# A change to a kernel

A Trainium2 kernel in raw Bass. Each change is traced through the code before it is run; then its result is given, and at the end why.

## The inputs

From the reference program:

~~~python
kernel_name = 'mk_conv_preact_d4_conv_nchw384_r4_a704d7'
~~~

The reference program's inputs, by name, type and shape:

~~~text
x: float32 [16, 96, 16, 16]
L0_conv_qkv_w: float32 [288, 96]
L0_conv_qkv_b: float32 [288]
L0_conv_proj_w: float32 [96, 96]
L0_conv_proj_b: float32 [96]
L0_conv_rpb_table: float32 [225, 12]
L0_conv_rel_index: int32 [64, 64]
L1_conv_w_qkv: float32 [96, 1152]
L1_conv_w_out: float32 [384, 96]
L1_conv_b_out: float32 [96]
L1_conv_pos_emb: float32 [15, 15]
L2_conv_w_dw: float32 [96, 1, 3, 3]
L2_conv_w_pw: float32 [96, 96, 1, 1]
L3_conv_q_w: float32 [96, 96]
L3_conv_q_gamma: float32 [96]
L3_conv_q_beta: float32 [96]
L3_conv_q_mean: float32 [96]
L3_conv_q_var: float32 [96]
L3_conv_k_w: float32 [96, 96]
L3_conv_k_gamma: float32 [96]
L3_conv_k_beta: float32 [96]
L3_conv_k_mean: float32 [96]
L3_conv_k_var: float32 [96]
L3_conv_v_w: float32 [96, 96]
L3_conv_v_gamma: float32 [96]
L3_conv_v_beta: float32 [96]
L3_conv_v_mean: float32 [96]
L3_conv_v_var: float32 [96]
L3_conv_p_w: float32 [96, 96]
L3_conv_p_gamma: float32 [96]
L3_conv_p_beta: float32 [96]
L3_conv_p_mean: float32 [96]
L3_conv_p_var: float32 [96]
~~~

## The kernel

This version passes the check below. Parts that the changes do not touch are left out, as marked.

~~~python
from contextlib import ExitStack
import numpy as np
import concourse.bass as bass
from concourse import mybir
F32 = mybir.dt.float32
BF16 = mybir.dt.bfloat16
I32 = mybir.dt.int32
ALU = mybir.AluOpType
ACT = mybir.ActivationFunctionType
AX = mybir.AxisListType
B, C, SIDE = 16, 96, 16
T = SIDE * SIDE
WIN, WT, NW = 8, 64, 4
HEADS, NP, NU, NH = 12, 3, 2, 2
GROUP = 3
EPS = 1e-5
NEG = -1e30
ROUND = 12582912.0
REL = (2 * WIN - 1) ** 2
PE_TAPS = 4
BIAS_KEYS = 14
REL_ROWS = 8
REL_LO = 128
HD0, HD1 = C // HEADS, 32
INNER = HEADS * HD1
PAIR_COLS = 2 * WT
CONSTS = {}
# ... lines 28 to 32 left out
N_CONST = _at
N_FIRST = CONSTS["group_mean"][1]
# ... lines 35 to 37 left out
    def put(name, value, rows=128):
        a, b = CONSTS[name]
        c[:rows, a:b] = value
# ... lines 41 to 64 left out
    def __init__(self, n, hd):
        self.n, self.hd = n, hd
        self.wide = hd == HD1
        self.slots = 1 if self.wide else NP
        self.plan = [("qk", 0, 3), ("qk", 1, 3), ("v", 0, 2), ("qk", 2, 3), ("v", 1, 2)] if self.wide else \
            [("q", 0, 3), ("k", 0, 2), ("v", 0, 2)]
        self.qk_uses = 3 if self.wide else 2
        self.v_uses = 2 if self.wide else 1
    def qk_indices(self):
        return [i for i, use in enumerate(self.plan) if use[0] != "v"]
    def v_index(self, j):
        return [i for i, use in enumerate(self.plan) if use[0] == "v"][j if self.wide else 0]
    def rank(self, i):
        return sum((use[0] == "v") == (self.plan[i][0] == "v") for use in self.plan[:i])
class AttentionSems:
    def __init__(self, sem, n):
# ... lines 81 to 94 left out
        self.divided = sem(f"l{n}_divided")
        self.turned = sem(f"l{n}_turned")
        self.heads_sb = sem(f"l{n}_heads_sb")
        self.out_ready = sem(f"l{n}_out_ready")
        self.y_ready = sem(f"l{n}_y_ready")
        self.residual = sem(f"l{n}_residual")
def build(nc, a, out):
    ctx = ExitStack()
    with ctx:
        ctx.enter_context(nc.allow_non_contiguous_dma(reason="small weights and tables, loaded once"))
        def sb(name, shape, dt=F32):
            return ctx.enter_context(nc.sbuf_tensor(name, shape, dt))
        def sem(name):
            return ctx.enter_context(nc.semaphore(name))
        bank = [ctx.enter_context(nc.psum_tensor(f"bank{i}", [128, 512], F32)) for i in range(8)]
        ps_scores = bank[0:2]
        ps_probsT = bank[2:4]
        ps_heads = bank[4]
        ps_qkv = bank[5:7]
        ps_mix = bank[7]
        x = sb("x", [C, B * T])
        cst = sb("cst", [128, N_CONST])
        def const(name, rows=128):
            lo, hi = CONSTS[name]
            return cst[0:rows, lo:hi]
# ... lines 120 to 156 left out
        bn_b = sb("bn_b", [C, 4])
        ident_b = sb("ident_b", [C, C], BF16)
        stats = sb("stats", [C, 6 * B])
        gn_sq = sb("gn_sq", [C, B])
# ... lines 161 to 187 left out
        count3 = [sb(f"count3_{i}", [C, 3, 2 * T], I32) for i in range(2)]
        qkv3 = [sb(f"qkv3_{i}", [C, 3, 2 * T], BF16) for i in range(2)]
        count_a = sb("count_a", [C, 2 * T], I32)
        kvT = sb("kvT", [128, 2, 4, C], BF16)
        kv = sb("kv", [C, 2, C])
        kv_parts = sb("kv_parts", [C, 2, 2, C], BF16)
        spike_a = sb("spike_a", [128, 2 * T], BF16)
# ... lines 195 to 225 left out
        gn_step = sem("gn_step")
        gn_pe = sem("gn_pe")
# ... lines 228 to 230 left out
        N_X = len(x_in)
        def wait(eng, s, v):
            if not (isinstance(v, int) and v <= 0):
                return eng.wait_ge(s, v)
        def x_of(s, n=1):
            return x[:, bass.ds(s * T, n * T)]
        def image(ap):
            return ap.rearrange("c (y x) -> c y x", x=SIDE)
        def by_window(ap):
            return ap.rearrange("c (w t) -> c w t", w=NW)
        def x_in_of(L, s):
            return (x_turned if L.wide else x)[:, bass.ds(s * T, T)]
        def image_of_windows(ap):
            return ap.rearrange("c (b y x) -> c y b x", b=2, x=WIN)
        def windows_of_image(ap):
            return ap.rearrange("c (y b x) -> c b y x", b=2, x=WIN)
        def shifted_pieces(image_like, turned):
            half = WIN // 2
            rolled = turned.rearrange("c (b y x) -> c b y x", b=2, x=WIN)
            pieces = []
            for rows, rows_rolled in ((slice(half, SIDE), slice(0, SIDE - half)), (slice(0, half), slice(SIDE - half, SIDE))):
                lines = image_like.rearrange("c (y x) -> c y x", x=SIDE)[:, rows]
                quarters = lines.rearrange("c y (b x) -> c y b x", x=half)
                pieces.append((lines[:, :, half:half + WIN], rolled[:, 0, rows_rolled]))
                pieces.append((quarters[:, :, 0:4:3], rolled[:, 1, rows_rolled].rearrange("c y (b x) -> c y b x", x=half)))
            return pieces
        block = ctx.enter_context(nc.Block())
        def sp_loads(sp):
# ... lines 259 to 270 left out
            for i in range(WIN):
                src = bass.AP(tensor=flipped.tensor, offset=flipped.offset + i * (2 * WIN - 1),
                              ap=[[1, WIN], [2 * WIN - 1, WIN], [1, WIN]])
                sp.dma_start(pos[i * WIN:(i + 1) * WIN, :].rearrange("q (y x) -> q y x", x=WIN), src).then_inc(pos_in, 16)
# ... lines 275 to 278 left out
        def p0_loads():
            yield p0_raw[:, :], a["L0_conv_proj_w"]
            yield p0_b[:, :], a["L0_conv_proj_b"].unsqueeze(1)
            yield cst[:, N_FIRST:], a["consts"][:, N_FIRST:]
        def small_loads():
            lo = CONSTS["ident"][0]
            yield small_ident[:, :], a["consts"][0:REL_ROWS, lo:lo + REL_ROWS]
            yield rel_of_row[:, :], a["consts"][0:REL_LO, CONSTS["rows"][0]:CONSTS["rows"][1]]
        def table_loads():
            yield table[:, 0, :], a["L0_conv_rpb_table"][0:REL_LO]
            yield table[0:REL - REL_LO, 1, :], a["L0_conv_rpb_table"][REL_LO:REL]
        def w0_loads():
            yield w0_raw[:, :, 0:C], a["L0_conv_qkv_w"].rearrange("(t o) i -> o t i", o=C)
            yield w0_raw[:, :, C:], a["L0_conv_qkv_b"].rearrange("(t o) -> o t", o=C).unsqueeze(2)
        def late_loads():
            yield w1[0:C, :], a["L1_conv_w_qkv"]
            yield p1[:, :, :], a["L1_conv_w_out"].rearrange("(p r) c -> r p c", p=NP)
            yield p1_b[:, :], a["L1_conv_b_out"].unsqueeze(1)
            yield dw[:, :], a["L2_conv_w_dw"].rearrange("c a y x -> c (a y x)")
            yield pw_raw[:, :], a["L2_conv_w_pw"].rearrange("o i y x -> o (i y x)")
            for j, name in enumerate("qkvp"):
                yield w3_raw[:, j, 0:C], a[f"L3_conv_{name}_w"]
                for i, what in enumerate(("gamma", "beta", "mean", "var")):
                    yield bn[:, i, j:j + 1], a[f"L3_conv_{name}_{what}"].unsqueeze(1)
# ... lines 303 to 306 left out
        def _(act):
            for dst, src in small_loads():
                act.dma_start(dst, src).then_inc(small_in, 16)
        done = {}
        TABLE_STEPS = 2 * 5
# ... lines 312 to 316 left out
        ZEROED_FIRST = len(zero_first) + 2
        ZEROED = ZEROED_FIRST + len(zero_next) + 2 * NH
        ZEROED_WIDE = len(zero_wide) + 2 * NH
        ZEROED_PADS = ZEROED_WIDE + len(zero_late) + 1
        ZEROED_LATE = ZEROED_PADS + len(pad)
        def pool_ones(v, hd, signal):
            for t in v:
                for h in range(NH):
                    nc.gpsimd.memset(t[h * WT:(h + 1) * WT, :, :, h * (hd + 1) + hd], 1.0).then_inc(signal, 1)
        def pool_prepare(pool):
# ... lines 327 to 333 left out
            def step(ins):
                nonlocal n
                n += 1
                ins.then_inc(table_split, 1)
                pool.wait_ge(table_split, n)
# ... lines 339 to 363 left out
            pool.wait_ge(zeroed_late, ZEROED_PADS)
        count = [0]
        def prep(ins):
            count[0] += 1
            ins.then_inc(dve_prep, 1)
            nc.vector.wait_ge(dve_prep, count[0])
        REL_COLS = WT * WT // REL_ROWS
        def by_key(cols):
            return cols.rearrange("r (g q) -> r g q", q=WT)
        def first_stats(dve, i):
            dve.wait_ge(x_in[i], 16)
            dve_stats(dve, 0, i * (B // N_X), B // N_X)
        def dve_prepare(dve):
# ... lines 377 to 380 left out
            step(nc.vector.tensor_copy(small_ident_b[:, :], small_ident[:, :]))
            done["rel_rows"] = count[0]
            def compare(i):
                of = slice(2 * i * WIN, 2 * (i + 1) * WIN)
                dve.wait_ge(rel_copied, 2 * i + 2)
                for t in range(2):
                    step(nc.vector.tensor_scalar(by_key(onehot[:, t, :])[:, :, of], by_key(rel_all)[:, :, of], rel_of_row[:, t:t + 1],
                                                 None, ALU.is_equal))
# ... lines 389 to 395 left out
            compare(3)
            done["onehot"] = count[0]
            first_stats(dve, 2)
            first_stats(dve, 3)
            for i, k0_ in enumerate(range(0, WT // 2, BIAS_KEYS)):
                n = min(BIAS_KEYS, WT // 2 - k0_)
                dve.wait_ge(bias_ready, i + 1)
                step(nc.vector.tensor_reduce(bias_half[:, :, k0_:k0_ + n], bank[2 + i][:, 0:n * 3 * HEADS].rearrange(
                    "q (k part g) -> q g k part", k=n, part=3), AX.X, ALU.add))
            done["bias_half"] = count[0]
            for h in range(2):
                step(nc.vector.tensor_copy(bias0[h * WT:(h + 1) * WT, :, h * 32:(h + 1) * 32], bias_half[h * WT:(h + 1) * WT, :, :]))
        def act_prepare(act):
# ... lines 409 to 411 left out
            for i in range(REL_ROWS):
                act.wait_ge(rel_spread, i + 1)
                nc.scalar.copy(by_half[:, :, :, i * WIN:(i + 1) * WIN],
                               bank[i % 3][:, :].rearrange("r (q h k) -> r h k q", h=2, k=WT // 2)).then_inc(rel_copied, 1)
            act.wait_ge(w0_turned, 1)
            for u in range(NU):
                nc.scalar.copy(
                    w0T[0:C + 1, 0:256].rearrange("c (t u r) -> c u t r", t=2, u=NU)[:, u, :, 0:48].rearrange("c t (p e) -> c t p e", p=NP),
                    bank[3][0:C + 1, 0:2 * C].rearrange("c (t p u e) -> c u t p e", t=2, p=NP, u=NU)[:, u]).then_inc(w0_copied, 1)
            nc.scalar.copy(w0T[0:C + 1, 256:], bank[3][0:C + 1, 2 * C:3 * C]).then_inc(w0_copied, 1)
        def act_bias(act):
            act.wait_ge(dve_prep, done["bias_half"])
            for h in range(2):
                nc.scalar.copy(bias0[h * WT:(h + 1) * WT, :, (1 - h) * 32:(2 - h) * 32],
                               bias_half[(1 - h) * WT:(2 - h) * WT, :, :]).then_inc(bias_copied, 1)
        def pe_prepare(pe):
            pe.wait_ge(dve_prep, done["rel_rows"])
            for i in range(REL_ROWS):
                wait(pe, rel_copied, i - 2)
                nc.tensor.matmul(bank[i % 3][:, :], small_ident_b[:, i:i + 1].broadcast_to([REL_ROWS, 128]), rel_rows_b,
                                 start=True, stop=True).then_inc(rel_spread, 1)
            pe.wait_ge(w0_in, W0_IN)
            pe.wait_ge(const_in, 16)
            for t in range(3):
                last = nc.tensor.transpose(bank[3][0:C + 1, t * C:(t + 1) * C], w0_raw[:, t, :], ident[0:C, 0:C])
            last.then_inc(w0_turned, 1)
        def pe_bias(pe):
# ... lines 439 to 441 left out
            for i, k0_ in enumerate(range(0, WT // 2, BIAS_KEYS)):
                if i == 1:
                    pe.wait_ge(w0_copied, NU + 1)
                for k in range(k0_, min(k0_ + BIAS_KEYS, WT // 2)):
                    for t, n in ((0, REL_LO), (1, REL - REL_LO)):
                        last = nc.tensor.matmul(bank[2 + i][:, (k - k0_) * 3 * HEADS:(k - k0_ + 1) * 3 * HEADS],
                                                onehot[0:n, t, k * 128:(k + 1) * 128], table_parts[0:n, t, :, :],
                                                start=(t == 0), stop=(t == 1))
                last.then_inc(bias_ready, 1)
        def pe_pos(pe):
            pe.wait_ge(pos_in, 16 * WIN)
            pe.wait_ge(p0_in, P0_IN)
            for j in range(2):
                both = const("perm", WT)[:, j * 128:(j + 1) * 128]
                for xb in range(j + 1):
                    def columns(ap, b):
                        return ap if j == 0 else ap.rearrange("q (y b x) -> q y b x", b=2, x=4)[:, :, b, :]
                    nc.tensor.matmul(columns(ps_mix[:, j * WT:(j + 1) * WT], xb), both, columns(pos[:, :], xb ^ 1),
                                     start=True, stop=True)
            return nc.tensor.transpose(ps_mix[0:C, 2 * WT:2 * WT + C], p0_raw[:, :], ident[0:C, 0:C])
        def dve_pos(dve):
            dve.wait_ge(weights_ready, 1)
            dve.wait_ge(p0_in, P0_IN)
            prep(nc.vector.tensor_tensor(bias1[:, :, :], ps_mix[:, 0:2 * WT].rearrange("p (j k) -> p j k", j=2),
                                         const("masks").rearrange("p (j k) -> p j k", j=2), ALU.add))
            prep(nc.vector.tensor_copy(p0T[0:C, :], ps_mix[0:C, 2 * WT:2 * WT + C]))
            done["pos"] = count[0]
        def pe_weights(pe, what):
            if what == "pos":
                last = pe_pos(pe)
            elif what == "w3":
                pe.wait_ge(dve_prep, done["w3_raw"])
                for j in range(4):
                    last = nc.tensor.transpose(ps_mix[0:C + 1, j * C:(j + 1) * C], w3_raw[:, j, :], ident[0:C, 0:C])
            elif what == "pw":
                pe.wait_ge(dve_prep, done["pw_abs"])
                last = nc.tensor.matmul(ps_mix[0:C, 0:1], ones[0:C, 0:C], pw_abs[:, :], start=True, stop=True)
            elif what == "pwT":
                pe.wait_ge(dve_prep, done["pw_u"])
                last = nc.tensor.transpose(ps_mix[0:C, 0:C], pw_u[:, :], ident[0:C, 0:C])
            last.then_inc(weights_ready, 1)
        def dve_weights_in(dve, what):
            step = prep
            if what == "pw":
                dve.wait_ge(late_in, LATE_IN)
                step(nc.vector.tensor_reduce(pw_abs[:, :], pw_raw[:, :], AX.X, ALU.add, apply_absolute_value=True))
                done["pw_abs"] = count[0]
            elif what == "w3":
                dve.wait_ge(pool_prep, 2)
# ... lines 491 to 496 left out
                step(nc.vector.tensor_copy(w3_raw[:, 3, C:], bn_b[:, 3:4]))
                done["w3_raw"] = count[0]
            elif what == "pwT":
                step(nc.vector.tensor_reduce(q_mean[:, 0:1], dw[:, :], AX.X, ALU.add, apply_absolute_value=True))
# ... lines 501 to 508 left out
        def dve_weights_out(dve, what):
# ... lines 510 to 512 left out
            elif what == "w3":
                dve.wait_ge(weights_ready, 3)
                step(nc.vector.tensor_copy(w3_rest[:, 1, :], ps_mix[0:C + 1, 0:4 * C]))
                done["w3"] = count[0]
            elif what == "pw":
                dve.wait_ge(weights_ready, 2)
                step(nc.vector.tensor_scalar(q_mean[:, 2:3], ps_mix[0:C, 0:1], 1.0 / (C * C), 1e-5, ALU.mult, ALU.max))
                done["pw"] = count[0]
                step(nc.vector.reciprocal(q_mean[:, 3:4], q_mean[:, 2:3]))
                step(nc.vector.tensor_scalar(pw_u[:, :], pw_raw[:, :], q_mean[:, 3:4], ROUND, ALU.mult, ALU.add))
# ... lines 523 to 526 left out
                step(nc.vector.tensor_scalar(pw_u[:, :], pw_u[:, :], q_mean[:, 2:3], None, ALU.mult))
                done["pw_u"] = count[0]
            elif what == "bn":
                w3 = w3_rest[:, 1, :]
# ... lines 531 to 536 left out
            elif what == "pwT":
                dve.wait_ge(weights_ready, 4)
                step(nc.vector.tensor_copy(pwT[:, :], ps_mix[0:C, 0:C]))
                done["pwT"] = count[0]
        def pool_weights(pool, what):
            if what == "pos":
                for i, t in enumerate(pad):
                    nc.gpsimd.memset(t[:, :, :, :], 0.0).then_inc(zeroed_late, 1)
                    pool.wait_ge(zeroed_late, ZEROED_PADS + i + 1)
            if what == "pw":
                pool.wait_ge(late_in, LATE_IN)
                nc.gpsimd.tensor_scalar(bn_t[:, :], bn[:, 3, :], EPS, None, ALU.add).then_inc(pool_prep, 1)
                pool.wait_ge(pool_prep, 1)
                nc.gpsimd.tensor_tensor(bn_r[:, :], bn_t[:, :], const("minus_half", C).broadcast_to([C, 4]),
                                        ALU.pow).then_inc(pool_prep, 1)
        def act_weights(act, what):
            if what == "pwT":
                act.wait_ge(dve_prep, done["pwT"])
                for t in range(PE_TAPS):
                    tap = 9 - PE_TAPS + t
                    nc.scalar.activation(tapT[:, t, :], pwT[:, :], ACT.Copy, scale=dw_u[:, tap:tap + 1]).then_inc(taps_copied, 1)
        STEPS, STEPS_IN = 7, 4
        SPAN = T // 2
        HB = B // 2
        def gn_count(layer, half):
            return layer * 2 + half + 1
        def dve_stats(dve, layer, s, n=1):
            for j in range(n):
                nc.vector.bn_stats(stats[:, bass.ds((s + j) * 6, 6)], (x_turned if layer == 1 else x)[:, bass.ds((s + j) * T, T)]).then_inc(stat, 1)
        def gn_stepper(dve, n):
            def step(ins):
                nonlocal n
                n += 1
                ins.then_inc(gn_step, 1)
                dve.wait_ge(gn_step, n)
            return step
        def dve_norm_in(dve, layer, half):
            step = gn_stepper(dve, (gn_count(layer, half) - 1) * STEPS)
            dve.wait_ge(stat, layer * B + (half + 1) * HB)
            of = slice(half * HB, (half + 1) * HB)
            pairs = slice(half * B, (half + 1) * B)
            mean, m2 = (stats[:, :].rearrange("c (n k) -> c k n", k=3)[:, k, pairs] for k in (1, 2))
            sides = stats[:, :].rearrange("c (b e k) -> c e k b", e=2, k=3)
            step(nc.vector.tensor_tensor(gn_in[:, 0:HB], sides[:, 0, 1, of], sides[:, 1, 1, of], ALU.add))
            step(nc.vector.tensor_tensor(gn_sq[:, :], mean, mean, ALU.mult))
            step(nc.vector.scalar_tensor_tensor(gn_sum[:, :], gn_sq[:, :], float(SPAN), m2, ALU.mult, ALU.add))
            both = gn_sum[:, :].rearrange("c (b e) -> c e b", e=2)
            step(nc.vector.tensor_tensor(gn_in[:, HB:2 * HB], both[:, 0, :], both[:, 1, :], ALU.add))
        def dve_norm_out(dve, layer, half):
            step = gn_stepper(dve, (gn_count(layer, half) - 1) * STEPS + STEPS_IN)
            of = slice(half * HB, (half + 1) * HB)
            dve.wait_ge(gn_pe, gn_count(layer, half))
            step(nc.vector.tensor_scalar(gn_negmean[:, of], ps_mix[0:C, 0:HB], -float(SPAN), None, ALU.mult))
            step(nc.vector.tensor_tensor(gn_m2[:, :], gn_negmean[:, of], gn_negmean[:, of], ALU.mult))
            step(nc.vector.scalar_tensor_tensor(gn_veps[:, :], ps_mix[0:C, HB:2 * HB], EPS, gn_m2[:, :], ALU.add, ALU.subtract))
        def pool_group_norm(pool, layer, half):
            n = gn_count(layer, half)
            of = slice(half * HB, (half + 1) * HB)
            pool.wait_ge(gn_step, n * STEPS)
            nc.gpsimd.tensor_tensor(gn_rstd[:, of], gn_veps[:, :], const("minus_half", C).broadcast_to([C, HB]),
                                    ALU.pow).then_inc(gn_done, 1)
            pool.wait_ge(gn_done, 2 * n - 1)
            nc.gpsimd.tensor_tensor(gn_shift[:, of], gn_negmean[:, of], gn_rstd[:, of], ALU.mult).then_inc(gn_done, 1)
        def gn_ready(eng, layer, half):
            eng.wait_ge(gn_done, 2 * gn_count(layer, half))
        def pe_group_norm(pe, layer, half):
            pe.wait_ge(gn_step, (gn_count(layer, half) - 1) * STEPS + STEPS_IN)
            nc.tensor.matmul(ps_mix[0:C, 0:2 * HB], const("group_mean", C), gn_in[:, :], start=True, stop=True).then_inc(gn_pe, 1)
        def bank_of(L, parity, i):
            b = (i + parity * len(L.plan)) % 2
            before = sum(L.plan[j][2] for j in range(i) if (j + parity * len(L.plan)) % 2 == b)
            return b, before
        def evacs(L, parity):
            tot = [0, 0]
            for i, use in enumerate(L.plan):
                tot[(i + parity * len(L.plan)) % 2] += use[2]
            return tot
        def evac_before(L, s, parity, b):
            both = evacs(L, 0)[b] + evacs(L, 1)[b]
            if isinstance(s, int):
                return s // 2 * both + (evacs(L, 0)[b] if s % 2 else 0)
            return s.pair * both + (evacs(L, 0)[b] if parity else 0)
        class Sample:
            def __init__(self, pair, parity):
                self.pair, self.parity = pair, parity
            def __add__(self, n):
                return self.pair * 2 + (self.parity + n)
            __radd__ = __add__
            def __mul__(self, n):
                return self.pair * (2 * n) + self.parity * n
            __rmul__ = __mul__
            def shift(self, n):
                return Sample(self.pair + (self.parity + n) // 2, (self.parity + n) % 2)
        def first_of(L, s):
            return L.wide and isinstance(s, int) and s == 0
        def moved(s, n):
            return s + n if isinstance(s, int) else s.shift(n)
        def parity(s):
            return s % 2 if isinstance(s, int) else s.parity
        def win_count(s, w):
            return s * NW + (w + 1)
        def pair_count(s, j):
            return s * 2 + (j + 1)
        def evac_sem(L, par, i):
            return (L.s.evac_a, L.s.evac_b)[bank_of(L, par, i)[0]]
        def evacuated(eng, L, s, i):
            par = parity(s)
            b, before = bank_of(L, par, i)
            eng.wait_ge(evac_sem(L, par, i), evac_before(L, s, par, b) + before + L.plan[i][2])
        def pe_qkv(pe, L, s, i0, i1):
# ... lines 647 to 649 left out
            for i in range(i0, i1):
# ... lines 651 to 659 left out
                if kind != "v":
                    w = w1 if L.wide else w0T
                    for half in {"q": (0,), "k": (1,), "qk": (0, 1)}[kind]:
                        col = half * (INNER if L.wide else 128) + j * 128
                        last = nc.tensor.matmul(o[:, half * T:(half + 1) * T], w[:, col:col + 128], xn[par][:, :],
                                                start=True, stop=True)
                    last.then_inc(L.s.qk_ready, 1)
# ... lines 667 to 670 left out
                for at_, w in enumerate(windows):
                    for h in range(NH):
                        last = nc.tensor.matmul(o[h * WT:(h + 1) * WT, at_ * n:(at_ + 1) * n], xn[par][:, w * WT:(w + 1) * WT],
                                                w_v[:, h], start=True, stop=True)
                last.then_inc(L.s.v_ready, 1)
        def pe_scores(pe, L, s, j):
# ... lines 677 to 685 left out
            for p in range(NP):
                for c in range(2):
                    w = 2 * j + c
                    for u in range(NU):
                        rows = slice(u * 64, (u + 1) * 64)
                        q = (q1 if L.wide else q0)[par][rows, p, w * WT:(w + 1) * WT]
                        k = k1[par][rows, p, w, :, :] if L.wide else k0[par][rows, w, :, :]
                        one = nc.tensor.matmul(ps_scores[u][c * WT:(c + 1) * WT, p * 128:(p + 1) * 128], q, k,
                                               start=True, stop=True)
                        if p == NP - 1 and c == 1:
                            one.then_inc(L.s.scores_ready, 1)
        def pe_transpose(pe, L, s, w):
            pe.wait_ge(L.s.shifted, win_count(s, w))
            wait(pe, L.s.probsT_sb, win_count(s, w - 2))
            for p in range(NP):
                last = nc.tensor.transpose(ps_probsT[w % 2][:, p * 128:(p + 1) * 128], probs[w][:, 2 * p:2 * p + 2, :], ident)
            last.then_inc(L.s.transposed, 1)
        def pe_values(pe, L, s, j):
# ... lines 704 to 713 left out
            for g in range(NP * NU):
                p, u = g // NU, g % NU
                for c in range(2):
                    at_ = (0 if L.wide else j * NP * NU * n) + g * n
                    v = (v1 if L.wide else v0)[par][:, 2 * j + c, g, :]
                    last = nc.tensor.matmul(ps_heads[c * WT:(c + 1) * WT, at_:at_ + n],
                                            probsT[2 * j + u][:, p * 128 + c * WT:p * 128 + (c + 1) * WT], v,
                                            start=True, stop=True)
            last.then_inc(L.s.pv_done, 1)
        def head_count(L, s, j):
            return pair_count(s, j) if L.wide else s + 1
        def heads_before(L, s, j, n):
            return pair_count(s, j - n) if L.wide else s + (1 - n)
        def head_buffer(L, s, j):
            return headsN[j if L.wide else parity(s)]
        def pe_turn(pe, L, s, j):
# ... lines 730 to 738 left out
            for p in range(NP if L.wide else 2):
                last = nc.tensor.transpose(ps_mix[0:rows, p * 128:(p + 1) * 128],
                                           head_buffer(L, s, j)[:, p * rows:(p + 1) * rows], ident)
            last.then_inc(L.s.turned, 1)
        def pe_out(pe, L, s):
            last_of = isinstance(s, int) and s == B - 1
            turned = moved(s, 1) if L.wide and not last_of else s
            pe.wait_ge(L.s.heads_sb, head_count(L, turned, 1 if turned is s else 0))
            if last_of and not L.wide:
                pe.wait_ge(L1.s.heads_sb, head_count(L1, 0, 0))
            wait(pe, L.s.y_ready, s * 1)
            o = ps_mix[0:C, 0:T]
            if L.wide:
                for p in range(NP):
                    last = nc.tensor.matmul(o, p1[:, p, :], heads1[parity(s)][:, p, :], start=(p == 0), stop=(p == NP - 1))
            else:
                last = nc.tensor.matmul(o, p0T[:, :], image_of_windows(heads0[parity(s)][:, :]), start=True, stop=True)
            last.then_inc(L.s.out_ready, 1)
        NORMS = [(layer, half) for layer in range(4) for half in range(2)]
        def pe_mix(pe, job, read):
            L, s = read
            wait(pe, L.s.y_ready, s + 1)
            if job in NORMS:
                pe_group_norm(pe, *job)
            elif job != "bn":
                pe_weights(pe, job)
        def act_norm(act, L, s):
            gn_ready(act, L.n, 0 if isinstance(s, int) and s < HB else 1)
            if isinstance(s, int) and s < 2 and L.n:
                act.wait_ge(L0.s.v_ready, (B - 1 + s) * L0.v_uses)
            wait(act, L.s.v_ready, s * L.v_uses - L.v_uses)
            src = x_in_of(L, s) if L.wide else windows_of_image(x_in_of(L, s))
            dst = xn[parity(s)][0:C, :]
            nc.scalar.activation(dst if L.wide else dst.rearrange("c (b y x) -> c b y x", b=2, x=WIN), src, ACT.Identity,
                                 bias=gn_shift[:, bass.ds(s * 1, 1)],
                                 scale=gn_rstd[:, bass.ds(s * 1, 1)]).then_inc(L.s.xn_ready, 1)
        def act_exp(act, L, s, w):
            act.wait_ge(L.s.transposed, win_count(s, w))
            wait(act, L.s.pv_done, pair_count(s, w // 2 - 2))
            nc.scalar.activation(probsT[w][:, :], ps_probsT[w % 2][:, 0:NP * 128], ACT.Exp).then_inc(L.s.probsT_sb, 1)
        def act_heads(act, L, s, j):
            act.wait_ge(L.s.turned, head_count(L, s, j))
            if L.wide:
                nc.scalar.copy(heads1[parity(s)][:, :, j * PAIR_COLS:(j + 1) * PAIR_COLS],
                               ps_mix[:, 0:NP * PAIR_COLS].rearrange("r (p q) -> r p q", p=NP)).then_inc(L.s.heads_sb, 1)
            else:
                nc.scalar.copy(heads0[parity(s)][0:C, :], ps_mix[0:C, 0:T]).then_inc(L.s.heads_sb, 1)
        def act_out(act, L, s):
            act.wait_ge(L.s.out_ready, s + 1)
            wait(act, L.s.residual, s * 4)
            if first_of(L, s):
                act.wait_ge(L0.s.residual, B * 4)
            nc.scalar.activation(y_attn[:, :], ps_mix[0:C, 0:T], ACT.Identity,
                                 bias=(p1_b if L.wide else p0_b)[:, 0:1]).then_inc(L.s.y_ready, 1)
# ... lines 793 to 806 left out
        def evac_k(eng, L, s, i, j, h):
            par = parity(s)
            b, _ = bank_of(L, par, i)
            src = by_window(ps_qkv[b][:, T:2 * T])
            lo = CONSTS["kmask1" if L.wide else "kmask0"][0] + h
            scale = cst[:, lo:lo + 1]
            dst = k1[par][:, j, :, h, :] if L.wide else k0[par][:, :, h, :]
            if eng == "act":
                return nc.scalar.activation(dst, src, ACT.Copy, scale=scale)
            return nc.vector.tensor_scalar(dst, src, scale, None, ALU.mult)
        def evac_v(eng, L, s, i, j, h):
            par = parity(s)
            b, _ = bank_of(L, par, i)
            rows, n = slice(h * WT, (h + 1) * WT), (2 if L.wide else NW) * NP * NU
            src = ps_qkv[b][rows, 0:n * L.hd].rearrange("k (g d) -> k g d", d=L.hd)
            dst = (v1 if L.wide else v0)[par][rows, 2 * j:2 * j + (2 if L.wide else NW), :, h * (L.hd + 1):h * (L.hd + 1) + L.hd]
            dst = dst.rearrange("k w g d -> k (w g) d")
            return nc.scalar.copy(dst, src) if eng == "act" else nc.vector.tensor_copy(dst, src)
        def evacuate(eng, who, L, s, i, first=0, end=99):
            kind, j, _ = L.plan[i]
# ... lines 827 to 857 left out
        def dve_max(dve, L, s, w):
            dve.wait_ge(L.s.biased, win_count(s, w))
            nc.vector.tensor_reduce(row_max[w][:, :], probs[w][:, :, :], AX.X, ALU.max).then_inc(L.s.maxed, 1)
        def dve_scores(dve, L, s, j, between=(), heads=()):
            for u in range(NU):
                dve_bias(dve, L, s, 2 * j + u)
            dve_max(dve, L, s, 2 * j)
            if heads:
                dve_heads(dve, *heads, 1)
            elif between:
                evacuate(dve, "dve", *between)
            dve_max(dve, L, s, 2 * j + 1)
        def dve_heads(dve, L, s, j):
            dve.wait_ge(L.s.pv_done, pair_count(s, j))
            wait(dve, L.s.turned, heads_before(L, s, j, 2))
            if first_of(L, s):
                dve.wait_ge(L0.s.turned, B - 1 + j)
            groups = HEADS if L.wide else 2 * HEADS
            src = ps_heads[:, 0:groups * (L.hd + 1)].rearrange("q (g d) -> q g d", g=groups)
# ... lines 877 to 882 left out
        def dve_new_x(dve, L, s):
            dve.wait_ge(L.s.residual, s * 4 + 4)
            dve_stats(dve, L.n + 1, s)
        def by_row(r):
            return r[:, :].unsqueeze(2).broadcast_to([128, NP * NU, WT])
        def pool_shift(pool, L, s, w):
            pool.wait_ge(L.s.maxed, win_count(s, w))
            nc.gpsimd.tensor_tensor(probs[w][:, :, :], probs[w][:, :, :], by_row(row_max[w]),
                                    ALU.subtract).then_inc(L.s.shifted, 1)
        def pool_residual(pool, L, s):
            pool.wait_ge(L.s.y_ready, s + 1)
            pool.wait_ge(gn_done, 2 * gn_count(L.n, 0))
            y = shifted_pieces(x_of(s), y_attn[:, :]) if L.wide else shifted_pieces(y_attn[:, :], x_in_of(L1, s))
            for (straight, turned), (old, new) in zip(y, shifted_pieces(x_of(s), x_in_of(L1, s))):
                if L.wide:
                    nc.gpsimd.tensor_tensor(old, turned, new, ALU.add).then_inc(L.s.residual, 1)
                else:
                    nc.gpsimd.tensor_tensor(new, straight, old, ALU.add).then_inc(L.s.residual, 1)
# ... lines 901 to 967 left out
        def dve_job_in(dve, job):
            if job in NORMS:
                dve_norm_in(dve, *job)
            else:
                dve_weights_in(dve, job)
# ... lines 973 to 1001 left out
        def pool_sample(pool, cur, prev, prev2, nxt, nxt2, norm):
            for w in (2, 3):
                pool_shift(pool, *cur, w)
            if prev2:
                pool_residual(pool, *prev2)
            if nxt:
                for w in (0, 1):
                    pool_shift(pool, *nxt, w)
            if norm in NORMS:
                pool_group_norm(pool, *norm)
            elif norm:
                pool_weights(pool, norm)
        def attention_layers(eng, body):
            def sample_of(i):
                if i < 0:
                    return None
                return (L0, i) if i < B else (L1, i - B) if i < 2 * B else None
            def one(i, norm=None):
                body(eng, *(sample_of(i + d) for d in (0, -1, -2, 1, 2)), norm)
            def loop(L, first, end):
                with eng.Fori(0, (end - first) // 2) as i:
                    for par in range(2):
                        at = Sample(i + first // 2, par)
                        body(eng, *((L, moved(at, d)) for d in (0, -1, -2, 1, 2)), None)
# ... lines 1026 to 1042 left out
        def pe_last(pe):
            pe_values(pe, L1, B - 1, 1)
            pe_turn(pe, L1, B - 1, 0)
            pe_taps(pe, 0, 0)
            pe_out(pe, L1, B - 2)
            pe_turn(pe, L1, B - 1, 1)
            pe_pointwise(pe, 0, 0)
            pe_out(pe, L1, B - 1)
        def act_last(act):
            act_heads(act, L1, B - 1, 0)
            act_out(act, L1, B - 2)
            act_heads(act, L1, B - 1, 1)
            act_l2_out(act, 0, 0)
            act_out(act, L1, B - 1)
        def dve_last(dve):
            dve_heads(dve, L1, B - 1, 1)
            dve_depthwise(dve, 1, 1)
            for s in (B - 2, B - 1):
                dve_new_x(dve, L1, s)
        def pool_last(pool):
            pool_residual(pool, L1, B - 2)
            pool_l2_residual(pool, 0, 0)
            pool_residual(pool, L1, B - 1)
        def pe_first(pe):
            pe_group_norm(pe, 0, 0)
            pe_qkv(pe, L0, 0, 0, 2)
            pe_bias(pe)
            pe_scores(pe, L0, 0, 0)
            pe_qkv(pe, L0, 0, 2, 3)
            pe_qkv(pe, L0, 1, 0, 2)
        def act_first(act):
            act.wait_ge(zeroed, ZEROED)
            act_norm(act, L0, 0)
            for i in range(2):
                evacuate(act, "act", L0, 0, i)
            act_norm(act, L0, 1)
            act_bias(act)
            for i in range(2):
                evacuate(act, "act", L0, 1, i)
        def dve_first(dve):
            dve_scores(dve, L0, 0, 0, (L0, 0, 2))
            dve.wait_ge(const_in, 16)
            prep(nc.vector.tensor_copy(ident_b[:, :], cst[0:C, 0:C]))
        def pool_first(pool):
            for w in (0, 1):
                pool_shift(pool, L0, 0, w)
        PAIRS = B // 2
        N2 = 2 * T
        def x_pair(j):
            return x[:, bass.ds(j * N2, N2)]
        l2_norm, l2_first, l2_tap, l2_pw, l2_y, l2_res = (sem("l2_" + n) for n in ("norm", "first", "tap", "pw", "y", "res"))
        def act_pad(act, j, par):
            for k in range(2):
                s = j * 2 + k
                gn_ready(act, 2, 0 if s < HB else 1)
                nc.scalar.activation(pad[par][:, 1:SIDE + 1, k, 1:SIDE + 1], image(x_of(s)), ACT.Identity,
                                     bias=gn_shift[:, bass.ds(s, 1)], scale=gn_rstd[:, bass.ds(s, 1)]).then_inc(l2_norm, 1)
        def tap_of(par, t):
            rows = pad[par][:, :, :, :].rearrange("c y b x -> c (y b) x")
            return rows[:, t // 3 * 2:t // 3 * 2 + 2 * SIDE, t % 3:t % 3 + SIDE]
        SUM_TAPS = 9 - PE_TAPS
        DVE_TAPS = SUM_TAPS - 1
        ps_sum = [b[0:C, :].rearrange("c (y x) -> c y x", x=SIDE) for b in bank[5:7]]
        def act_first_tap(act, j, par):
            act.wait_ge(l2_norm, j * 2 + 2)
            wait(act, l2_tap, (j - 1) * DVE_TAPS)
            if j == 1:
                evacuated(act, L1, B - 1, L1.v_index(1))
            nc.scalar.activation(ps_sum[par], tap_of(par, 0), ACT.Copy, scale=dw_u[:, 0:1]).then_inc(l2_first, 1)
        def dve_depthwise(dve, j, par, i0=0, i1=DVE_TAPS):
            if i0 == 0:
                dve.wait_ge(l2_first, j + 1)
            for i in range(i0, i1):
                if i:
                    dve.wait_ge(l2_tap, j * DVE_TAPS + i)
                if i == DVE_TAPS - 1:
                    wait(dve, l2_pw, j - 1)
                y = conv[par][:, :, :] if i == DVE_TAPS - 1 else ps_sum[par]
                nc.vector.scalar_tensor_tensor(y, tap_of(par, 1 + i), dw_u[:, 1 + i:2 + i], ps_sum[par],
                                               ALU.mult, ALU.add).then_inc(l2_tap, 1)
        def pe_taps(pe, j, par):
            pe.wait_ge(l2_norm, j * 2 + 2)
            wait(pe, l2_y, j - 1)
            o = bank[par][0:C, :].rearrange("c (y x) -> c y x", x=SIDE)
            for t in range(PE_TAPS):
                nc.tensor.matmul(o, tapT[:, t, :], tap_of(par, SUM_TAPS + t), start=(t == 0), stop=False)
        def pe_pointwise(pe, j, par):
            pe.wait_ge(l2_tap, j * DVE_TAPS + DVE_TAPS)
            nc.tensor.matmul(bank[par][0:C, :], pwT[:, :], conv[par][:, :, :].rearrange("c y x -> c (y x)"),
                             start=False, stop=True).then_inc(l2_pw, 1)
        def act_l2_out(act, j, par):
            act.wait_ge(l2_pw, j + 1)
            wait(act, l2_res, j - 1)
            nc.scalar.copy(y_out[par][:, :].rearrange("c (b y x) -> c y b x", b=2, x=SIDE),
                           bank[par][0:C, :].rearrange("c (y b x) -> c y b x", b=2, x=SIDE)).then_inc(l2_y, 1)
        def pool_l2_residual(pool, j, par):
            pool.wait_ge(l2_y, j + 1)
            pool.wait_ge(gn_done, 2 * gn_count(2, 0))
            nc.gpsimd.tensor_tensor(x_pair(j), y_out[par][:, :], x_pair(j), ALU.add).then_inc(l2_res, 1)
        def dve_l2_stats(dve, j):
            dve.wait_ge(l2_res, j + 1)
            dve_stats(dve, 3, j * 2, 2)
        def pe_l2(pe):
            for j in range(1, PAIRS):
                pe_taps(pe, j, j % 2)
                pe_pointwise(pe, j, j % 2)
                if j == 1:
                    pe_group_norm(pe, 2, 1)
                if j == 5:
                    pe_group_norm(pe, 3, 0)
        def act_l2(act):
            for j in range(PAIRS):
                if j:
                    act_l2_out(act, j, j % 2)
                if j + 2 < PAIRS:
                    act_pad(act, j + 2, j % 2)
                    act_first_tap(act, j + 2, j % 2)
                if j == PAIRS - 2:
                    act_l3(act, -3)
                    act_l3_norm(act, 1, 1)
        def dve_l2(dve):
            dve_norm_in(dve, 2, 1)
            for j in range(2, PAIRS):
                dve_depthwise(dve, j, j % 2)
                if j == 2:
                    dve_norm_out(dve, 2, 1)
                if j == 6:
                    dve_norm_out(dve, 3, 0)
                if j == 7:
                    dve_l3_spike(dve, 0, 0)
                dve_l2_stats(dve, j - 2)
                if j == 5:
                    dve_norm_in(dve, 3, 0)
            dve_l2_stats(dve, PAIRS - 2)
        def pool_l2(pool):
            for j in range(1, PAIRS):
                pool_l2_residual(pool, j, j % 2)
                if j == 1:
                    pool_group_norm(pool, 2, 1)
                if j == 5:
                    pool_group_norm(pool, 3, 0)
        l3 = {n: sem("l3_" + n) for n in ("norm", "spike", "qkv", "count", "clipped", "turned", "turned_sb", "kv", "kv_step",
                                          "attn", "count_a", "spike_a", "proj", "out")}
        stored = [sem(f"l3_stored{i}") for i in range(2)]
        ATTN_SCALE = float(np.float32(12 ** -0.5 * 2)) / 64
        ps_attn3, ps_proj3, ps_qkv3, ps_turn3, ps_kv3 = bank[0], bank[1], bank[2:5], bank[5], bank[6]
        def act_l3_norm(act, j, par):
            wait(act, l3["spike"], j - 1)
            for k in range(2):
                s = j * 2 + k
                gn_ready(act, 3, 0 if s < HB else 1)
                nc.scalar.activation(xn3[par][:, k * T:(k + 1) * T], x_of(s), ACT.Relu, bias=gn_shift[:, s:s + 1],
                                     scale=gn_rstd[:, s:s + 1]).then_inc(l3["norm"], 1)
        def dve_l3_spike(dve, j, par):
            dve.wait_ge(l3["norm"], j * 2 + 2)
            wait(dve, l3["qkv"], j * 3 - 3)
            nc.vector.tensor_scalar(spike_in[par][0:C, :], xn3[par][:, :], 4, None, ALU.min).then_inc(l3["spike"], 1)
        def pe_l3_qkv(pe, j, par, i0, i1):
            if i0 == 0:
                pe.wait_ge(l3["spike"], j + 1)
            for i in range(i0, i1):
                if j:
                    pe.wait_ge(l3["count"], (j - 1) * 3 + (i + 1))
                for part in range(3):
                    last = nc.tensor.matmul(ps_qkv3[i][0:C, :], w3_parts[:, part, i * C:(i + 1) * C], spike_in[par][:, :],
                                            start=(part == 0), stop=(part == 2))
                last.then_inc(l3["qkv"], 1)
        def act_l3_count(act, j, par, i0, i1):
            for i in range(i0, i1):
                act.wait_ge(l3["qkv"], j * 3 + (i + 1))
                if i == 0:
                    wait(act, l3["clipped"], j * 3 - 3)
                nc.scalar.activation(count3[par][:, i, :], ps_qkv3[i][0:C, :], ACT.Relu, bias=bn_b[:, i:i + 1],
                                     scale=bn_s4[:, i:i + 1]).then_inc(l3["count"], 1)
        def dve_l3_clip(dve, j, par, i0, i1):
            for i in range(i0, i1):
                dve.wait_ge(l3["count"], j * 3 + (i + 1))
                if i == 0:
                    wait(dve, l3["attn"], j - 1)
                nc.vector.tensor_scalar(qkv3[par][:, i, :], count3[par][:, i, :], 4, None, ALU.min).then_inc(l3["clipped"], 1)
        turned = ps_turn3[:, :].bitcast(BF16)[:, 0:8 * C].rearrange("t (k b c) -> t k b c", k=2, c=C)
        def pe_l3_turn(pe, j, par):
            pe.wait_ge(l3["clipped"], j * 3 + 3)
            wait(pe, l3["turned_sb"], j)
            for k in range(2):
                for b in range(4):
                    last = nc.tensor.transpose(turned[:, k, b, :], qkv3[par][:, 1 + k, b * 128:(b + 1) * 128], ident_b[:, :])
            last.then_inc(l3["turned"], 1)
        def act_l3_turn(act, j, par):
            act.wait_ge(l3["turned"], j + 1)
            wait(act, l3["kv"], j)
            nc.scalar.copy(kvT[:, :, :, :], turned).then_inc(l3["turned_sb"], 1)
        def pe_l3_kv(pe, j, par):
            pe.wait_ge(l3["turned_sb"], j + 1)
            wait(pe, l3["kv_step"], j * 3)
            for b in range(4):
                last = nc.tensor.matmul(ps_kv3[0:C, b // 2 * C:(b // 2 + 1) * C], kvT[:, 0, b, :], kvT[:, 1, b, :],
                                        start=(b % 2 == 0), stop=(b % 2 == 1))
            last.then_inc(l3["kv"], 1)
        def dve_l3_kv(dve, j, par):
            dve.wait_ge(l3["kv"], j + 1)
            nc.vector.tensor_tensor(kv[:, :, :], ps_kv3[0:C, 0:2 * C].rearrange("d (b e) -> d b e", b=2),
                                    const("head_blocks", C).unsqueeze(1).broadcast_to([C, 2, C]), ALU.mult).then_inc(l3["kv_step"], 1)
            wait(dve, l3["attn"], j)
            dve.wait_ge(l3["kv_step"], j * 3 + 1)
            nc.vector.tensor_copy(kv_parts[:, 0, :, :], kv[:, :, :]).then_inc(l3["kv_step"], 1)
            dve.wait_ge(l3["kv_step"], j * 3 + 2)
            nc.vector.tensor_tensor(kv_parts[:, 1, :, :], kv[:, :, :], kv_parts[:, 0, :, :], ALU.subtract).then_inc(l3["kv_step"], 1)
        def pe_l3_attn(pe, j, par):
            pe.wait_ge(l3["kv_step"], j * 3 + 3)
            wait(pe, l3["count_a"], j)
            if j == 0:
                pe.wait_ge(l2_y, PAIRS)
            for b in range(2):
                for part in range(2):
                    last = nc.tensor.matmul(ps_attn3[0:C, b * T:(b + 1) * T], kv_parts[:, part, b, :],
                                            qkv3[par][:, 0, b * T:(b + 1) * T], start=(part == 0), stop=(part == 1))
            last.then_inc(l3["attn"], 1)
        def act_l3_attn(act, j, par):
            act.wait_ge(l3["attn"], j + 1)
            wait(act, l3["spike_a"], j)
            nc.scalar.activation(count_a[:, :], ps_attn3[0:C, :], ACT.Relu, scale=ATTN_SCALE).then_inc(l3["count_a"], 1)
        def dve_l3_attn(dve, j, par):
            dve.wait_ge(l3["count_a"], j + 1)
            wait(dve, l3["proj"], j)
            nc.vector.tensor_scalar(spike_a[0:C, :], count_a[:, :], 4, None, ALU.min).then_inc(l3["spike_a"], 1)
        def pe_l3_proj(pe, j, par):
            pe.wait_ge(l3["spike_a"], j + 1)
            wait(pe, l3["out"], j)
            if j == 0:
                pe.wait_ge(l2_y, PAIRS)
            for part in range(3):
                last = nc.tensor.matmul(ps_proj3[0:C, :], w3_parts[:, part, 3 * C:4 * C], spike_a[:, :],
                                        start=(part == 0), stop=(part == 2))
            last.then_inc(l3["proj"], 1)
        def dve_l3_out(dve, j, par):
            dve.wait_ge(l3["proj"], j + 1)
            nc.vector.tensor_tensor(x_pair(j), ps_proj3[0:C, :], x_pair(j), ALU.add).then_inc(l3["out"], 1)
        def sp_l3(sp):
            for j in range(PAIRS):
                sp.wait_ge(l3["out"], j + 1)
                sp.dma_start(out[j * 2:j * 2 + 2].rearrange("b c h w -> c b (h w)"),
                             x_pair(j).rearrange("c (b t) -> c b t", b=2)).then_inc(stored[j % 2], 16)
        L3_STEPS = range(-3, PAIRS + 1)
        def pair3(j):
            return [(j, j % 2)] if 0 <= j < PAIRS else []
        def pe_l3(pe, i):
            for at in pair3(i - 1):
                pe_l3_proj(pe, *at)
            for at in pair3(i):
                pe_l3_attn(pe, *at)
            for at in pair3(i + 2):
                pe_l3_qkv(pe, *at, 0, 1)
            for at in pair3(i + 1):
                pe_l3_turn(pe, *at)
            for at in pair3(i + 2):
                pe_l3_qkv(pe, *at, 1, 2)
            if i == 0:
                pe_group_norm(pe, 3, 1)
            for at in pair3(i + 1):
                pe_l3_kv(pe, *at)
            for at in pair3(i + 2):
                pe_l3_qkv(pe, *at, 2, 3)
        def act_l3(act, i):
            for at in pair3(i):
                act_l3_attn(act, *at)
            for at in pair3(i + 2):
                act_l3_count(act, *at, 0, 1)
            for at in pair3(i + 1):
                act_l3_turn(act, *at)
            if i != -2:
                for at in pair3(i + 3):
                    act_l3_norm(act, *at)
            for at in pair3(i + 2):
                act_l3_count(act, *at, 1, 3)
        def dve_l3(dve, i):
            for at in pair3(i - 1):
                dve_l3_out(dve, *at)
            for at in pair3(i):
                dve_l3_attn(dve, *at)
            for at in pair3(i + 2):
                dve_l3_clip(dve, *at, 0, 1)
            for at in pair3(i + 1):
                dve_l3_kv(dve, *at)
            for at in pair3(i + 3):
                dve_l3_spike(dve, *at)
            for at in pair3(i + 2):
                dve_l3_clip(dve, *at, 1, 3)
            if i == -1:
                dve_l2_stats(dve, PAIRS - 1)
                dve_norm_in(dve, 3, 1)
            if i == 0:
                dve_norm_out(dve, 3, 1)
        @block.vector
        def _(dve):
            dve_prepare(dve)
            dve_first(dve)
            attention_layers(dve, dve_sample)
            dve_last(dve)
            dve_l2(dve)
            for i in L3_STEPS[1:]:
                dve_l3(dve, i)
        @block.tensor
        def _(pe):
            pe_prepare(pe)
            pe_first(pe)
            attention_layers(pe, pe_sample)
            pe_last(pe)
            pe_l2(pe)
            for i in L3_STEPS[1:]:
                pe_l3(pe, i)
        @block.scalar
        def _(act):
            act_prepare(act)
            act_first(act)
            attention_layers(act, act_sample)
            act_last(act)
            act_l2(act)
            for i in L3_STEPS[1:]:
                act_l3(act, i)
        @block.gpsimd
        def _(pool):
            pool_prepare(pool)
            pool_first(pool)
            attention_layers(pool, pool_sample)
            pool_last(pool)
            pool_l2(pool)
            pool_group_norm(pool, 3, 1)
        @block.sync
        def _(sp):
            sp_l3(sp)
            for one in stored:
                sp.wait_ge(one, 16 * PAIRS // 2)
def kernel(**inputs):
# ... lines 1377 to 1380 left out
    for name, value in [*inputs.items(), ("consts", constants())]:
# ... lines 1382 to 1385 left out
        aps[name] = nc.dram_tensor(f"in_{name}", value.shape, mybir.dt.from_np(value.dtype), kind="ExternalInput").ap()
    out = nc.dram_tensor("out_0_dram", (B, C, SIDE, SIDE), F32, kind="ExternalOutput").ap()
# ... lines 1388 to 1390 left out
~~~

## The check

Each version is built for the chip and then run in the instruction-level simulator with its race detector on. The run must end, and the outputs must be finite and agree with the reference within bounds. A version can fail by a data race, a semaphore race, a deadlock, NaN or inf, wrong values, a read of memory that it has not written, or a refusal by the build. The simulator fills memory that was never written with NaN and refuses most reads of bytes that still belong to an earlier tile. The race detector takes semaphore waits and drains, with what follows from them, as order. Queue order serves between TensorE's matmuls and transposes, except in the row-tile case below; on another engine it does not order a compute instruction's write after an earlier compute instruction's read, whatever the distance. It also counts as data races, when nothing orders them, two engines on one PSUM bank and 32-partition quadrant, reads included; two matmuls from different row tiles of one tiling mode into one bank and quadrant; and two Pool instructions in which different Q7 cores both read or both write the same 16 partitions, the cores being counted from each operand's start partition. A wait on an engine's compute instruction covers its earlier compute instructions. Most reads of SBUF or PSUM bytes last written under another tensor's name are refused, padding included.

## Change 1, to the kernel above

~~~diff
--- before.py
+++ after.py
@@ -1181,11 +1181,11 @@
                     pool_group_norm(pool, 2, 1)
                 if j == 5:
                     pool_group_norm(pool, 3, 0)
-        l3 = {n: sem("l3_" + n) for n in ("norm", "spike", "qkv", "count", "clipped", "turned", "turned_sb", "kv", "kv_step",
+        l3 = {n: sem("l3_" + n) for n in ("norm", "spike", "qkv", "count", "clipped", "turned", "k_sb", "v_sb", "kv", "kv_step",
                                           "attn", "count_a", "spike_a", "proj", "out")}
         stored = [sem(f"l3_stored{i}") for i in range(2)]
         ATTN_SCALE = float(np.float32(12 ** -0.5 * 2)) / 64
-        ps_attn3, ps_proj3, ps_qkv3, ps_turn3, ps_kv3 = bank[0], bank[1], bank[2:5], bank[5], bank[6]
+        ps_attn3, ps_proj3, ps_qkv3, ps_turn3, ps_kv3 = bank[0], bank[1], bank[2:5], (bank[5], bank[7]), bank[6]
         def act_l3_norm(act, j, par):
             wait(act, l3["spike"], j - 1)
             for k in range(2):
@@ -1220,20 +1220,26 @@
                 if i == 0:
                     wait(dve, l3["attn"], j - 1)
                 nc.vector.tensor_scalar(qkv3[par][:, i, :], count3[par][:, i, :], 4, None, ALU.min).then_inc(l3["clipped"], 1)
-        turned = ps_turn3[:, :].bitcast(BF16)[:, 0:8 * C].rearrange("t (k b c) -> t k b c", k=2, c=C)
+        turned = [b[:, :].bitcast(BF16)[:, 0:4 * C].rearrange("t (b c) -> t b c", c=C) for b in ps_turn3]
         def pe_l3_turn(pe, j, par):
             pe.wait_ge(l3["clipped"], j * 3 + 3)
-            wait(pe, l3["turned_sb"], j)
+            wait(pe, l3["k_sb"], j)
+            wait(pe, l3["v_sb"], j)
             for k in range(2):
                 for b in range(4):
-                    last = nc.tensor.transpose(turned[:, k, b, :], qkv3[par][:, 1 + k, b * 128:(b + 1) * 128], ident_b[:, :])
+                    last = nc.tensor.transpose(turned[k][:, b, :], qkv3[par][:, 1 + k, b * 128:(b + 1) * 128], ident_b[:, :])
             last.then_inc(l3["turned"], 1)
         def act_l3_turn(act, j, par):
             act.wait_ge(l3["turned"], j + 1)
             wait(act, l3["kv"], j)
-            nc.scalar.copy(kvT[:, :, :, :], turned).then_inc(l3["turned_sb"], 1)
+            nc.scalar.copy(kvT[:, 0, :, :], turned[0]).then_inc(l3["k_sb"], 1)
+        def dve_l3_turn(dve, j, par):
+            dve.wait_ge(l3["turned"], j + 1)
+            wait(dve, l3["kv"], j)
+            nc.vector.tensor_copy(kvT[:, 1, :, :], turned[1]).then_inc(l3["v_sb"], 1)
         def pe_l3_kv(pe, j, par):
-            pe.wait_ge(l3["turned_sb"], j + 1)
+            pe.wait_ge(l3["k_sb"], j + 1)
+            pe.wait_ge(l3["v_sb"], j + 1)
             wait(pe, l3["kv_step"], j * 3)
             for b in range(4):
                 last = nc.tensor.matmul(ps_kv3[0:C, b // 2 * C:(b // 2 + 1) * C], kvT[:, 0, b, :], kvT[:, 1, b, :],
@@ -1323,6 +1329,7 @@
             for at in pair3(i + 2):
                 dve_l3_clip(dve, *at, 0, 1)
             for at in pair3(i + 1):
+                dve_l3_turn(dve, *at)
                 dve_l3_kv(dve, *at)
             for at in pair3(i + 3):
                 dve_l3_spike(dve, *at)
~~~

### Trace

1. The hunks in order.
 - Semaphores: `turned_sb` is replaced by `k_sb` and `v_sb`.
 - `ps_turn3` goes from `bank[5]` to `(bank[5], bank[7])`.
 - `turned` becomes a list of two bf16 views, each `[128, 4, 96]`; `pe_l3_turn` waits on both new semaphores and puts K (k=0) in bank 5 and V (k=1) in bank 7.
 - `act_l3_turn` copies only `kvT[:, 0]`; a new `dve_l3_turn` copies `kvT[:, 1]` from bank 7.
 - `pe_l3_kv` waits on both copies.
 - `dve_l3` calls `dve_l3_turn` just before `dve_l3_kv`.

2. Shapes and legality. Each view is 4 * 96 = 384 bf16 = 768 bytes, inside one 2 KiB bank. `tensor_copy` reads bf16 from PSUM and writes bf16 to SBUF; the Trainium skill's PSUM page lets VectorE read any dtype at its own element alignment. Each transpose writes runs of 96 elements with unit step, even in length and 4-byte aligned, so every pair of 2-byte slots is an aligned word. All rows of `turned[1]` that DVE reads are written by the transposes (128 output partitions from 96 input ones). Nothing fails here.

3. Semaphore counts. Trip j=0: `wait(pe, l3["k_sb"], 0)` is skipped, and PE raises `turned` to 1. ACT raises `k_sb` to 1 and DVE raises `v_sb` to 1; `pe_l3_kv(0)` waits for 1 and 1. Trip j=3: PE waits for 3 and 3, both copies wait for `turned` >= 4 and `kv` >= 3. Trip j=7: 7, then 8 and 8. Each semaphore has one incrementing engine, so no wait can be met by a different increment. The printed uses of `turned_sb` are all replaced.

4. Could the queues block? At i=0 PE runs attn(0), qkv(2, 0), turn(1), qkv(2, 1), group norm (3,1), kv(1), qkv(2, 2). DVE runs attn(0), clip(2, 0), turn(1), kv(1), spike(3), clip(2, 1..2), norm_out(3,1). DVE's clip(2, 0) needs `count` 7, which follows PE's qkv(2, 0), issued before turn(1). DVE's turn(1) needs `turned` 2 and `kv` 1, both from PE instructions ahead of kv(1). PE's kv(1) needs `v_sb` 2, which DVE gives after clip(2, 0). ACT's attn(0), count(2, 0), turn(1) follow the same order. No cycle.

5. `kvT`: the two copies write disjoint halves and each waits `kv` >= j, so the previous matmuls have read their half. `pe_l3_kv` waits for both. This is closed by the two `pe.wait_ge` lines.

6. Bank 7 is `ps_mix = bank[7]`. Who else uses it once L3 begins? `pe_group_norm` writes `ps_mix[0:C, 0:2 * HB]`, i.e. columns 0:16 fp32, partitions 0 to 95. `dve_norm_out` reads those same columns. For (3,0) the matmul is at j=5 in `pe_l2` and the read at j=6 in `dve_l2`. PE's first turn(0) waits `clipped` >= 3, which DVE raises later than that read, and a wait on a compute instruction of an engine covers its earlier compute instructions. Layer 1's ACT reads of `ps_mix` in `act_out` precede ACT's `count` increments, which clip waits for. So the entry to bank 7 is ordered.

7. The remaining user is group norm (3,1). In `pe_l3`, `if i == 0: pe_group_norm(pe, 3, 1)` stands after `pe_l3_turn` of pair 1 and before `pe_l3_kv` of pair 1. So the sequence on PE is: V of pair 1 into bank 7, qkv(2, 1), then a matmul with `start=True` into columns 0:16 of bank 7. Is DVE's read of V of pair 1 finished by then?
 - The matmul's own wait is `gn_step` >= (8 - 1) * 7 + 4 = 53. DVE reaches 53 in `dve_norm_in(dve, 3, 1)` at the end of i=-1, before its turn(1) at i=0.
 - The qkv(2, 1) in between waits `count` >= (2 - 1) * 3 + 2 = 5, from ACT's count of pair 1, at i=-1.
 - The earlier qkv(2, 0) waits `spike` >= 3, raised by DVE at i=-1.
 - The only wait for V of pair 1, `pe.wait_ge(l3["v_sb"], j + 1)` with j=1, is in kv(1), after the matmul.
 Nothing orders the matmul after DVE's `tensor_copy(kvT[:, 1, :, :], turned[1])`. Both depend on turn(1), DVE's through `turned` >= 2, and are free otherwise.

8. Do the bytes overlap, and not merely the bank? Columns 0:16 fp32 are bytes 0:64, which are bf16 columns 0:32 of V's block b=0. The matmul writes partitions 0:96, which DVE's copy reads. This is a direct write against read, and also two engines on bank 7 in quadrants 0 to 2. The Trainium skill's PSUM page says the hardware does not arbitrate such an access. If the matmul lands first, 32 bf16 columns of V on tokens 0 to 95 are replaced by means, which would give wrong values too.

9. A second place: `dve_norm_out(dve, 3, 1)` reads bank 7 at the end of DVE's i=0, after clip(2, 1..2). PE's turn(2) at i=1 waits `clipped` >= 9, which clip(2, 2) gives before norm_out. Its `k_sb` and `v_sb` waits are >= 2, earlier still. The preceding proj(0) waits `spike_a` 1, attn(1) waits `kv_step` 6, qkv(3, 0) waits `spike` 4 and `count` 7; all of these DVE increments precede norm_out(3,1), and the ACT ones do not follow it. So the V transposes of pair 2 are not ordered after the read of the group-norm result either.

10. Bank 5 keeps its former order: K alone is written there, and ACT's `k_sb` is waited for. No new conflict.

11. Weighing. Steps 7 and 8 give an unordered write and read of bank 7 at i=0, reached on every run because no semaphore links them; step 9 gives another a little later. The corrupted V of step 8 would be a consequence, behind the race detector's report. No deadlock or build refusal comes earlier in the printed lines. The forecast is a data race on `bank7` between the layer 3 group-norm matmul and DVE's V copy.

Verdict before the run: it fails with a data race (chance of passing: 3 in 100).

### Result

The version failed with a data race.

~~~text
PsumBankConflict: PSUM bank conflict (core 0): DVE READ(bank7) and the earlier PE WRITE(bank7) both use PSUM bank 7, partitions 0-31, and nothing orders them: the earlier instruction is PE instruction #2677 and engine DVE is only synchronized with PE instructions through #2673.
Prior Instruction I-4107 :  PE Matmult wait:S[gn_step]>=53 out=[dt.float32@bank7_set:[[512, 96], [1, 16]]] in=[dt.float32@gn_in_set:[[16, 96], [1, 16]], dt.float32@cst_set+138:[[842, 96], [1, 96]]] start_tensor_calc=True stop_tensor_calc=True tile_size=(128, 128) tile_position=(0, 0)  update:S[gn_pe]++1
Current Instruction I-1397 : DVE TensorCopy wait:S[l3_kv]>=1 out=[dt.bfloat16@kvT_set+384:[[768, 128], [1, 384]]] in=[dt.bfloat16@bank7_set:[[1024, 128], [1, 384]]]  update:S[l3_v_sb]++1
~~~

## Trying a fix

Step 7 found this: matmul I-4107 carries `gn_step` >= 53, while I-1397, the V copy waiting `l3_kv` >= 1, is ordered only through PE #2673, before matmul #2677. Step 9 names the second gap, pair 2's transposes after the statistics reads. This repair is to order bank 7 at both places.

~~~diff
--- before.py
+++ after.py
@@ -1226,4 +1226,6 @@
             wait(pe, l3["k_sb"], j)
             wait(pe, l3["v_sb"], j)
+            if j == 2:
+                pe.wait_ge(gn_step, gn_count(3, 1) * STEPS)
             for k in range(2):
                 for b in range(4):
@@ -1304,8 +1306,8 @@
             for at in pair3(i + 2):
                 pe_l3_qkv(pe, *at, 1, 2)
+            for at in pair3(i + 1):
+                pe_l3_kv(pe, *at)
             if i == 0:
                 pe_group_norm(pe, 3, 1)
-            for at in pair3(i + 1):
-                pe_l3_kv(pe, *at)
             for at in pair3(i + 2):
                 pe_l3_qkv(pe, *at, 2, 3)
~~~

The matmul now follows the `v_sb` >= 2 wait of `pe_l3_kv` for pair 1. The wait for `gn_step` >= 56 puts pair 2's transposes after all three steps of `dve_norm_out`. The new risk is a deadlock: DVE reaches 56 needing `gn_pe` 8 and pair 2's clips, all fed by PE work at i=0, before turn(2) at i=1, so no cycle forms. The left-out lines leave a small doubt. Chance of passing: 93 in 100.

The patched version passed the check.

The run confirms that the group-norm matmul placed after `pe_l3_kv`, with the `gn_step` >= 56 wait, passes the check; it was not run on a chip. The patch cures the fault and keeps V in `bank[7]`. It gives up the freedom of that matmul to run beside the V copy, and holds pair 2's transposes until the statistics are read. The added wait was not tested alone; step 9 is its ground.

## Why change 1 failed

The deciding rule, from the message and the Trainium skill's PSUM page, is that two engines may not use one bank and quadrant unordered. That page measures collisions with wrong data, so a chip can give wrong results when the two accesses overlap in time; the bytes overlap too.

Before the change, `turned` lay in `bank[5]`, apart from the group norm in `ps_mix`.

The trace in hindsight. The forecast was right. Step 7 decided it, and the message confirms its pair of instructions.

One statement in step 7 is false: "The only wait for V of pair 1" is in kv(1). `wait(pe, l3["v_sb"], j)` in `pe_l3_turn` for pair 2 also waits for 2. It too comes after the group-norm matmul, so the finding stands.

Step 9's second fault recounts as real: turn(2) waits for `clipped` 9 and `v_sb` 2, both raised before `dve_norm_out(dve, 3, 1)`. The message does not show it, and no run tested it alone. The patched version closes it with the wait for `gn_step` >= 56, the count after the last step of that function.

To carry over. When a buffer moves into a PSUM bank that another job still uses, list that bank's remaining uses in each engine's issue order. Check that semaphore waits, direct or through a chain, order every two engines' accesses to one quadrant of it: each matmul after the other engine's last read as well as that engine's read after an earlier matmul.
